# Re-packing of the feed-forward phase's SBUF so that x1 sits over the adjacency matrix, with an earlier clear and reload of x1

A Trainium2 kernel in raw Bass, reviewed for correctness before it was run.

## The reference

~~~python
import numpy as np
import jax
import jax.numpy as jnp
def _softmax(x, axis=-1):
    return jax.nn.softmax(x, axis=axis)
def _gelu(x):
    return jax.nn.gelu(x, approximate=True)
def _silu(x):
    return jax.nn.silu(x)
def _sigmoid(x):
    return jax.nn.sigmoid(x)
def _layernorm(x, axis=-1, eps=1e-05):
    m = jnp.mean(x, axis=axis, keepdims=True)
    v = jnp.var(x, axis=axis, keepdims=True)
    return (x - m) / jnp.sqrt(v + eps)
def _scatter_add(tgt, idx, src, axis=0):
    return tgt.at[idx].add(src)
def _segment_sum(src, seg, n):
    return jax.ops.segment_sum(src, seg, n)
kernel_name = 'mk_gnn_ffn_d1_gnn_r32_d83b63'
def setup_inputs(seed: int=0):
    np.random.seed(seed)
    _w = jnp.asarray
    def _rec_inputs():
        import jax
        import jax.numpy as jnp
        _gk = jax.random.key(seed)
        x = -0.0003713 + 1 * jax.random.normal(jax.random.fold_in(_gk, 1), (3125, 256), jnp.float32)
        _s = jax.random.randint(jax.random.fold_in(_gk, 2), (25000,), 0, 3125, jnp.int32)
        _d = jax.random.randint(jax.random.fold_in(_gk, 3), (25000,), 0, 3125, jnp.int32)
        _loop = jnp.arange(3125, dtype=jnp.int32)
        src = jnp.concatenate([_s, _d, _loop])
        dst = jnp.concatenate([_d, _s, _loop])
        _o = jnp.argsort(dst, stable=True)
        src = src[_o]
        dst = dst[_o]
        return (x, src, dst)
    x, src, dst = _rec_inputs()
    def _L0_gnn_setup():
        import jax, jax.numpy as jnp
        import numpy as np
        N_NODES = 50000
        N_EDGES = 25000
        D = 256
        NUM_STEPS = 6
        key = jax.random.key(seed)
        ks = jax.random.split(key, 12)
        s = 1.0 / np.sqrt(D)
        return {'node_feats': jax.random.normal(ks[0], (N_NODES, D), jnp.float32), 'W1': jax.random.normal(ks[1], (D, D), jnp.float32) * s, 'b1': jax.random.normal(ks[2], (D,), jnp.float32) * s, 'W2': jax.random.normal(ks[3], (D, D), jnp.float32) * s, 'b2': jax.random.normal(ks[4], (D,), jnp.float32) * s, 'W_ih': jax.random.normal(ks[5], (3 * D, D), jnp.float32) * s, 'b_ih': jax.random.normal(ks[6], (3 * D,), jnp.float32) * s, 'W_hh': jax.random.normal(ks[7], (3 * D, D), jnp.float32) * s, 'b_hh': jax.random.normal(ks[8], (3 * D,), jnp.float32) * s, 'src': jax.random.randint(ks[9], (N_EDGES,), 0, N_NODES, jnp.int32), 'dst': jax.random.randint(ks[10], (N_EDGES,), 0, N_NODES, jnp.int32)}
    _L0_gnn_all = _L0_gnn_setup()
    _L0_gnn_in = {k: v for k, v in _L0_gnn_all.items() if k in ('W1', 'b1', 'W2', 'b2', 'W_ih', 'b_ih', 'W_hh', 'b_hh')}
    del _L0_gnn_all
    def _L0_ffn_setup():
        import jax, jax.numpy as jnp
        import numpy as np
        D_MODEL = 256
        EXPERT_DIM = 512
        NUM_EXPERTS = 8
        TOP_K = 2
        SEQ_LEN = 64
        BATCH = 2
        key = jax.random.key(seed)
        ks = jax.random.split(key, 8)
        s = 0.02
        x = jax.random.normal(ks[0], (SEQ_LEN, BATCH, D_MODEL), dtype=jnp.float32)
        Wg = jax.random.normal(ks[1], (D_MODEL, NUM_EXPERTS), dtype=jnp.float32) * s
        bg = jax.random.normal(ks[2], (NUM_EXPERTS,), dtype=jnp.float32) * s
        bias = jnp.zeros((NUM_EXPERTS,), dtype=jnp.float32)
        W1 = jax.random.normal(ks[3], (NUM_EXPERTS, D_MODEL, EXPERT_DIM), dtype=jnp.float32) * s
        b1 = jax.random.normal(ks[4], (NUM_EXPERTS, EXPERT_DIM), dtype=jnp.float32) * s
        W2 = jax.random.normal(ks[5], (NUM_EXPERTS, EXPERT_DIM, D_MODEL), dtype=jnp.float32) * s
        b2 = jax.random.normal(ks[6], (NUM_EXPERTS, D_MODEL), dtype=jnp.float32) * s
        return {'x': x, 'Wg': Wg, 'bg': bg, 'bias': bias, 'W1': W1, 'b1': b1, 'W2': W2, 'b2': b2}
    _L0_ffn_all = _L0_ffn_setup()
    _L0_ffn_in = {k: v for k, v in _L0_ffn_all.items() if k in ('Wg', 'bg', 'bias', 'W1', 'b1', 'W2', 'b2')}
    del _L0_ffn_all
    return {'x': x, 'src': src, 'dst': dst, 'L0_gnn_W1': _L0_gnn_in['W1'], 'L0_gnn_b1': _L0_gnn_in['b1'], 'L0_gnn_W2': _L0_gnn_in['W2'], 'L0_gnn_b2': _L0_gnn_in['b2'], 'L0_gnn_W_ih': _L0_gnn_in['W_ih'], 'L0_gnn_b_ih': _L0_gnn_in['b_ih'], 'L0_gnn_W_hh': _L0_gnn_in['W_hh'], 'L0_gnn_b_hh': _L0_gnn_in['b_hh'], 'L0_ffn_Wg': _L0_ffn_in['Wg'], 'L0_ffn_bg': _L0_ffn_in['bg'], 'L0_ffn_bias': _L0_ffn_in['bias'], 'L0_ffn_W1': _L0_ffn_in['W1'], 'L0_ffn_b1': _L0_ffn_in['b1'], 'L0_ffn_W2': _L0_ffn_in['W2'], 'L0_ffn_b2': _L0_ffn_in['b2']}
def reference(x, src, dst, L0_gnn_W1, L0_gnn_b1, L0_gnn_W2, L0_gnn_b2, L0_gnn_W_ih, L0_gnn_b_ih, L0_gnn_W_hh, L0_gnn_b_hh, L0_ffn_Wg, L0_ffn_bg, L0_ffn_bias, L0_ffn_W1, L0_ffn_b1, L0_ffn_W2, L0_ffn_b2):
    import jax
    import jax.numpy as jnp
    def _L0_gnn_ref(node_feats, W1, b1, W2, b2, W_ih, b_ih, W_hh, b_hh, src, dst):
        import jax, jax.numpy as jnp
        import numpy as np
        N_NODES = 50000
        N_EDGES = 25000
        D = 256
        NUM_STEPS = 6
        n_nodes = node_feats.shape[0]
        for _ in range(NUM_STEPS):
            h = jnp.maximum(node_feats @ W1.T + b1, 0.0) @ W2.T + b2
            msg = jax.ops.segment_sum(h[src], dst, num_segments=n_nodes)
            gx = msg @ W_ih.T + b_ih
            gh = node_feats @ W_hh.T + b_hh
            xr, xz, xn = jnp.split(gx, 3, axis=-1)
            hr, hz, hn = jnp.split(gh, 3, axis=-1)
            r = jax.nn.sigmoid(xr + hr)
            z = jax.nn.sigmoid(xz + hz)
            n = jnp.tanh(xn + r * hn)
            node_feats = (1.0 - z) * n + z * node_feats
        return node_feats
    def _L0_ffn_ref(x, Wg, bg, bias, W1, b1, W2, b2):
        import jax, jax.numpy as jnp
        import numpy as np
        D_MODEL = 256
        EXPERT_DIM = 512
        NUM_EXPERTS = 8
        TOP_K = 2
        SEQ_LEN = 64
        BATCH = 2
        x_flat = x.reshape(-1, D_MODEL)
        gate_logits = x_flat @ Wg + bg + bias
        topk_vals, topk_idx = jax.lax.top_k(gate_logits, TOP_K)
        topk_w = jax.nn.softmax(topk_vals, axis=-1)
        combine = (jax.nn.one_hot(topk_idx, NUM_EXPERTS, dtype=x.dtype) * topk_w[..., None]).sum(axis=1)
        h = jax.nn.relu(jnp.einsum('td,edh->teh', x_flat, W1) + b1)
        y = jnp.einsum('teh,ehd->ted', h, W2) + b2
        out = jnp.einsum('ted,te->td', y, combine)
        return out.reshape(x.shape)
    x = x + _L0_gnn_ref(_layernorm(x, axis=-1), L0_gnn_W1, L0_gnn_b1, L0_gnn_W2, L0_gnn_b2, L0_gnn_W_ih, L0_gnn_b_ih, L0_gnn_W_hh, L0_gnn_b_hh, src, dst)
    x = x + _L0_ffn_ref(_layernorm(x, axis=-1)[None], L0_ffn_Wg, L0_ffn_bg, L0_ffn_bias, L0_ffn_W1, L0_ffn_b1, L0_ffn_W2, L0_ffn_b2)[0]
    return x
_drawn_inputs = setup_inputs
def setup_inputs(seed=0):
    import zlib
    import numpy as np
    out = dict(_drawn_inputs(seed))
    spreads = {'L0_ffn_bias': (0.0, 0.1)}
    factors = {'L0_ffn_bg': 7.317, 'L0_ffn_b1': 8.0, 'L0_ffn_b2': 6.003}
    for name, (base, spread) in spreads.items():
        noise = np.random.default_rng([zlib.crc32(name.encode()), seed]).standard_normal(out[name].shape)
        drawn = base * np.exp(spread * noise) if base else spread * noise
        out[name] = jnp.asarray(drawn.astype(out[name].dtype))
    for name, factor in factors.items():
        out[name] = (out[name] * factor).astype(out[name].dtype)
    return out
~~~

## The kernel before

This version passed the check below.

Parts that the change does not touch are left out, as marked.

~~~python
from contextlib import ExitStack
import concourse.bass as bass
from concourse import mybir
F32 = mybir.dt.float32
F32R = mybir.dt.float32r
F16 = mybir.dt.float16
F8 = mybir.dt.float8e4
I32 = mybir.dt.int32
U16 = mybir.dt.uint16
U32 = mybir.dt.uint32
ALU = mybir.AluOpType
ACT = mybir.ActivationFunctionType
AX = mybir.AxisListType
P = 128
N = 3125
D = 256
E = 53125
STEPS = 6
DT = D // P
NT = (N + P - 1) // P
NPAD = NT * P
TAIL = N - (NT - 1) * P
G3 = 3 * D
GT = G3 // P
WIN_TILES = (4, 4, 4, 4, 3, 3, 3)
NW = len(WIN_TILES)
WIN_T0 = [sum(WIN_TILES[:w]) for w in range(NW)]
WIN_COL = [t * P for t in WIN_T0]
WIN_LEN = [n * P for n in WIN_TILES]
WIN_LEN[-1] = N + N % 2 - WIN_COL[-1]
SW = 16
NSL = (N + SW - 1) // SW
GROUP = 28
RING = 4
NSL = (NSL + GROUP - 1) // GROUP * GROUP
TURNS = NSL // GROUP
ACOLS = NSL * SW
KEY = 512
NCH = (E + P - 1) // P
BE = P // 2
NB = (E + BE - 1) // BE
CG = (NB + P - 1) // P
CB = (CG + 1) // 2 * P
SLOTS = 3
TURN_SLOTS = GROUP * SLOTS
SL_T = (NSL + P - 1) // P
EXACT8 = 16
USES = (NT + 1) // 2
USE_WIN = [max(w for w in range(NW) if WIN_T0[w] <= min(2 * u + 1, NT - 1)) for u in range(USES)]
EARLY = max(u for u in range(USES) if USE_WIN[u] < NW - 1) + 1
FILL_A = sum(USE_WIN[u] < 3 for u in range(USES))
FILL_B = EARLY
RELU_BANK = [(2, 3, 0, 1)[u % 4] if u < EARLY else 2 + (u - EARLY + 1) % 2 for u in range(USES)]
GATE_OPS = 9
NX = 8
HID = 512
HT = HID // P
TILE = 512
TT = TILE // P
MAX_TILES = (2 * N + NX * (TILE - 1)) // TILE
SLOT_ROWS = (MAX_TILES + 1) * TILE
OUT_TILES = 5
LG = (NT + 3) // 4
BLOCKS = NX * HT
CHUNKS = 2 * DT * NX
LEAD = GATE_OPS
def gnn_ffn(nc, x, src, dst, W1, b1, W2, b2, W_ih, b_ih, W_hh, b_hh, Wg, bg, bias, F1, fb1, F2, fb2, out):
    stack = ExitStack()
    with stack:
        sems = {}
        def sem(name):
            if name not in sems:
                sems[name] = stack.enter_context(nc.semaphore(name))
            return sems[name]
        def allocator(scope):
            return lambda name, shape, dt: scope.enter_context(nc.sbuf_tensor(name, shape, dt))
        sb = allocator(stack)
        bank = [stack.enter_context(nc.psum_tensor(f"bank{i}", [P, 512], F32)) for i in range(8)]
        ident = sb("ident", [P, P], F32)
        tile_scope = ExitStack()
        ab = allocator(tile_scope)
        raw_scope = ExitStack()
        raw = [allocator(raw_scope)(f"raw{i}", [P, HID], F32) for i in range(4)]
        raw_scope.close()
        h_hi = ab("h_hi", [P, HT, TILE], F32R)
        h_lo = ab("h_lo", [P, HT, TILE], F32R)
        act_h = [ab(f"act_h{i}", [P, TILE], F32) for i in range(2)]
        slot_x = ab("slot_x", [P, TT, D], F32)
        slot_y = ab("slot_y", [P, TT, D], F32)
        xt_hi = ab("xt_hi", [P, DT, TILE], F32R)
        xt_lo = ab("xt_lo", [P, DT, TILE], F32R)
        out_bias = ab("out_bias", [P, NX, D], F32)
        eid = ab("eid", [P, NT, NX], F32)
# ... lines 94 to 96 left out
        hot2 = ab("hot2", [P, NT, NX], F32)
        chosen = ab("chosen", [P, NT, NX], F16)
        tile_scope.close()
        edge_scope = ExitStack()
        eb = allocator(edge_scope)
        e_tmp = eb("e_tmp", [P, CG, P], I32)
        diag = eb("diag", [P, 2, CG, P], F32)
        lim_b = eb("lim_b", [P, 2, CG * P], F32)
        block_id = eb("block_id", [P, CG * P], F32)
        mask = eb("mask", [P, CG * P], F32)
        picked = eb("picked", [P, CG, NSL * SLOTS], F32)
        edge_scope.close()
        x_hi = sb("x_hi", [P, DT, NPAD], F32R)
        x_lo = sb("x_lo", [P, DT, NPAD], F32R)
        slow_flag = sb("slow_flag", [1, 1], I32)
        gnn = ExitStack()
        gb = allocator(gnn)
        w1t = [gb(f"w1t_{p}", [P, DT, D], F32R) for p in ("hi", "lo")]
        wct = [gb(f"wct_{p}", [P, DT, G3], F32R) for p in ("hi", "lo")]
        wht = [gb(f"wht_{p}", [P, DT, G3], F32R) for p in ("hi", "lo")]
        b1_rows = gb("b1_rows", [P, D], F32R)
        ones_r = gb("ones_r", [P, P], F32R)
# ... lines 119 to 121 left out
        degree = gb("degree", [P, ACOLS], U16)
        prep = ExitStack()
        pp = allocator(prep)
        xa = pp("xa", [P, NT, D], F32)
        w1n = pp("w1n", [P, DT, D], F32)
# ... lines 127 to 129 left out
        wit = pp("wit", [P, DT, G3], F32)
        e_src = pp("e_src", [P, CG, P], I32)
        e_dst = pp("e_dst", [P, CG, P], I32)
        e_f = [pp(f"e_f{i}", [P, CG, P], F32) for i in range(3)]
        lim = pp("lim", [P, 2, CG], F32)
        prep.close()
        adj_scope = ExitStack()
        planes_scope = ExitStack()
        planes = allocator(planes_scope)("planes", [P, 2, NT, 512], F16)
        planes_scope.close()
        adj = allocator(adj_scope)("adj", [P, NT, ACOLS], F8)
        bs = ExitStack()
        bb = allocator(bs)
        key_t = bb("key_t", [P, CB], F32)
        row_t = bb("row_t", [P, CB], F32)
# ... lines 145 to 150 left out
        turn_row = bb("turn_row", [P, TURN_SLOTS], F32)
        iota_key = bb("iota_key", [P, NT * SW], F16)
        iota_row = bb("iota_row", [P, P], F16)
        slice_off = bb("slice_off", [P, NSL], F32)
        hot_key = [bb(f"hot_key{s}", [P, NT * SW], F16) for s in range(2 * SLOTS)]
        hot_row = [bb(f"hot_row{s}", [P, P], F16) for s in range(2 * SLOTS)]
        stage = [bb(f"stage{i}", [P, NT, 2 * SW], F8) for i in range(2)]
        trash = [bb(f"trash{i}", [P, NT * SW], F16) for i in range(RING)]
        over = bb("over", [P, NSL], F32)
        zero_rows = bb("zero_rows", [P, D], F32)
        bound_row = bb("bound_row", [1, 2 * 2 * P], I32)
        bound = bb("bound", [P, 2, 2], I32)
        slice_id = bb("slice_id", [P, 2], F32)
        bnd = bb("bnd", [P, 2, 2], F32)
        small = bb("small", [P, 16], F32)
        smalli = bb("smalli", [P, 16], I32)
        b1_col = bb("b1_col", [P, DT], F32)
        b2_col = bb("b2_col", [P, DT], F32)
        bih_col = bb("bih_col", [P, GT], F32)
        bhh_col = bb("bhh_col", [P, GT], F32)
        b1_diag = bb("b1_diag", [P, 2, D], F32)
        st = bb("st", [P, NT, 6], F32)
        mv = bb("mv", [P, NT, 2], F32)
        rstd = bb("rstd", [P, NT], F32)
        expo = bb("expo", [P, NT], F32)
        ones_h = bb("ones_h", [P, P], F16)
        ones_f = bb("ones_f", [P, P], F32)
        more = bb("more", [P, SL_T + 2], F32)
        minus_exact = bb("minus_exact", [P, 1], F32)
        bs.close()
        steps = ExitStack()
        ss = allocator(steps)
        r_hi = ss("r_hi", [P, NT, D], F16)
        r_lo = ss("r_lo", [P, NT, D], F16)
        m_hi = ss("m_hi", [P, DT, 512], F32R)
        m_lo = ss("m_lo", [P, DT, 512], F32R)
        gate_a = ss("gate_a", [P, 512], F32)
        gate_z = ss("gate_z", [P, 512], F32)
        x_new = ss("x_new", [P, DT, 512], F32)
        steps.close()
        adj_scope.close()
        gnn.close()
        ffn = ExitStack()
        fb = allocator(ffn)
        final = ExitStack()
        y_pair = allocator(final)("y_pair", [P, NT, 2, D], F32)
        final.close()
        logit_scope = ExitStack()
        logit_t = allocator(logit_scope)("logit_t", [NX, NPAD], F32)
        logit_scope.close()
        f1w = [fb(f"f1w_{p}", [P, DT, NX, HID], F32R) for p in ("hi", "lo")]
        f2w = [fb(f"f2w_{p}", [P, HT, NX, D], F32R) for p in ("hi", "lo")]
        x1 = fb("x1", [P, NT, D], F32)
        hid_bias = fb("hid_bias", [P, BLOCKS], F32)
        top = fb("top", [P, 6, NT], F32)
        slot_of = fb("slot_of", [P, 2, NT], U32)
        tiles_of = fb("tiles_of", [P, NX + 1], I32)
        wg = fb("wg", [P, DT, NX], F32)
        bg_b = fb("bg_b", [P, 2, NX], F32)
        hid_bias_rows = fb("hid_bias_rows", [BLOCKS, P], F32)
        wg_r = [fb(f"wg_{p}", [P, DT, NX], F32R) for p in ("hi", "lo")]
        norm2 = ExitStack()
        nb = allocator(norm2)
        ident_r = nb("ident_r", [P, P], F32R)
        st2 = nb("st2", [P, NT, 6], F32)
        mv2 = nb("mv2", [P, NT, 2], F32)
        rstd2 = nb("rstd2", [P, NT], F32)
        expo2 = nb("expo2", [P, NT], F32)
        norm2.close()
        gate = ExitStack()
        tb = allocator(gate)
        all_ones = tb("all_ones", [P, P], F16)
        before = tb("before", [P, P], F16)
        valid = tb("valid", [P, 2], F32)
        room = tb("room", [P, 2, NX], F32)
        roomi = tb("roomi", [P, NX], I32)
        gate.close()
        ffn.close()
        x1_dram = nc.dram_tensor("x1_scratch", (NPAD, D), F32, kind="Internal").ap()
        slot_in = nc.dram_tensor("slot_in", (SLOT_ROWS, D), F32, kind="Internal").ap()
        slot_out = nc.dram_tensor("slot_out", (SLOT_ROWS, D), F32, kind="Internal").ap()
        plane_dram = [nc.dram_tensor(f"plane_scratch{i}", (P, NT, ACOLS), F16, kind="Internal").ap() for i in range(2)]
        bound_dram = nc.dram_tensor("bound_scratch", (2 * P, 2), I32, kind="Internal").ap()
        inputs = sem("inputs")
        block = stack.enter_context(nc.Block())
        exact_part = [trash[i] for i in range(2)]
        EXACT_STORED = 32 * NSL + 1
        def if_slow(engine):
            engine.wait_ge(sem("slow_flag"), 1)
            slow = engine.value_load(slow_flag[0:1, 0:1], min_val=0, max_val=1)
            return slow
        def half(s, w, f):
            return s * (2 * NW) + 2 * w + f
        @block.sync
        def _(sp):
            sp.wait_ge(sem("edges_clear"), 2)
            whole = NB - 2
            full = whole // P * P
            rest = whole - full
            for buf, inp in ((e_src, src), (e_dst, dst)):
                for h in range(2):
                    e0 = h * BE
                    sp.dma_start(buf[:, 0:full // P, e0:e0 + BE], inp[e0:e0 + full * BE].rearrange("(g p e) -> p g e", p=P, e=BE)).then_inc(sem("edges"), 16)
                    e1 = full * BE + e0
                    sp.dma_start(buf[0:rest, full // P, e0:e0 + BE], inp[e1:e1 + rest * BE].rearrange("(p e) -> p e", e=BE)).then_inc(sem("edges"), 16)
                sp.dma_start(buf[rest:rest + 1, full // P, 0:E - whole * BE], inp[whole * BE:E].rearrange("(a e) -> a e", a=1)).then_inc(sem("edges"), 16)
            last = E - (NB - 1) * BE
# ... lines 258 to 273 left out
            sp.dma_start(bound_dram.rearrange("(t p) b -> p t b", p=P), bound[:]).then_inc(sem("bound_out"), 16)
            sp.wait_ge(sem("bound_out"), 16)
            sp.dma_start(bound_row[:], bound_dram.rearrange("(a p) b -> a (p b)", a=1)).then_inc(sem("bound_in"), 16)
            slow = if_slow(sp)
            with sp.If(slow > 0):
                with sp.Fori(0, NSL) as sl:
                    c0 = sp.snap(sl * SW)
                    sp.wait_ge(sem("exact_split"), sl + 1)
                    for i in range(2):
                        sp.dma_start(plane_dram[i][:, :, bass.ds(c0, SW)], exact_part[i][:].rearrange("p (q c) -> p q c", c=SW))\
                          .then_inc(sem("exact_stored"), 16)
                sp.wait_ge(sem("exact_stored"), EXACT_STORED)
                def load_planes(w):
                    n, c0 = WIN_LEN[w], WIN_COL[w]
                    for i in range(2):
                        sp.dma_start(planes[:, i, :, 0:n], plane_dram[i][:, :, c0:c0 + n]).then_inc(sem("planes_in"), 16)
                for w in range(NW):
                    load_planes(w)
                    sp.wait_ge(sem("exact_deg_sum"), w + 1)
                load_planes(0)
                with sp.Fori(0, STEPS - 1) as s:
                    for w in range(NW):
                        sp.wait_ge(sem("msg_sums"), half(s, w, 2))
                        load_planes((w + 1) % NW)
                for w in range(NW - 1):
                    sp.wait_ge(sem("msg_sums"), half(STEPS - 1, w, 2))
                    load_planes(w + 1)
            sp.wait_ge(sem("x1_clear"), 1)
            sp.dma_start(x1[:, 0:NT - 1, :], x[0:(NT - 1) * P, :].rearrange("(t p) d -> p t d", p=P)).then_inc(sem("x_again"), 16)
            sp.dma_start(x1[0:TAIL, NT - 1, :], x[(NT - 1) * P:N, :]).then_inc(sem("x_again"), 16)
            sp.dma_start(wg[:], Wg.rearrange("(t p) e -> p t e", p=P)).then_inc(sem("gate_in"), 16)
            sp.dma_start(bg_b[:, 0, :], bg.rearrange("(a e) -> a e", a=1).broadcast_to([P, NX])).then_inc(sem("gate_in"), 16)
            sp.dma_start(bg_b[:, 1, :], bias.rearrange("(a e) -> a e", a=1).broadcast_to([P, NX])).then_inc(sem("gate_in"), 16)
            sp.dma_start(hid_bias_rows[:], fb1.rearrange("e (t p) -> (e t) p", p=P)).then_inc(sem("gate_in"), 16)
            sp.wait_ge(sem("x1_sum"), USES)
            sp.dma_start(x1_dram.rearrange("(t p) d -> p t d", p=P), x1[:]).then_inc(sem("x1_out"), 16)
            sp.wait_ge(sem("logits"), 1)
            for e in range(NX):
                sp.dma_start(out_bias[:, e, :], fb2[e:e + 1, :].broadcast_to([P, D])).then_inc(sem("out_bias_in"), 16)
            for c in range(CHUNKS):
                e, k = c // 4, c % 4
                if c >= 4:
                    sp.wait_ge(sem("chunk_lo"), c - 3)
                if k < DT:
                    sp.dma_start(raw[c % 4][:], F1[e, k * P:(k + 1) * P, :]).then_inc(sem(f"chunk_in{c % 4}"), 16)
                else:
                    h0 = (k - DT) * 2 * P
                    sp.dma_start(raw[c % 4][:].rearrange("p (t d) -> p t d", t=2),
                                 F2[e, h0:h0 + 2 * P, :].rearrange("(t p) d -> p t d", p=P)).then_inc(sem(f"chunk_in{c % 4}"), 16)
            sp.wait_ge(sem("scattered"), 16 * 2 * NT)
            def load_tile(r0):
                sp.dma_start(slot_x[:], slot_in[bass.ds(r0, TILE), :].rearrange("(j p) d -> p j d", p=P)).then_inc(sem("tile_in"), 16)
            load_tile(0)
            sp.dma_start(x1[:], x1_dram.rearrange("(t p) d -> p t d", p=P)).then_inc(sem("x1_in"), 16)
            tiles = sp.value_load(tiles_of[0:1, NX:NX + 1], min_val=0, max_val=MAX_TILES)
            with sp.Fori(0, tiles) as t:
                r0 = sp.snap(t * TILE)
                r1 = sp.snap(t * TILE + TILE)
                sp.wait_ge(sem("tile_turned"), t + 1)
                load_tile(r1)
                sp.wait_ge(sem("y_ready"), 2 * t + 4)
                sp.dma_start(slot_out[bass.ds(r0, TILE), :].rearrange("(j p) d -> p j d", p=P), slot_y[:]).then_inc(sem("y_stored"), 16)
            for g in range(NT // OUT_TILES):
                t0, t1 = g * OUT_TILES, (g + 1) * OUT_TILES
                sp.wait_ge(sem("summed"), t1)
                if t1 < NT:
                    sp.dma_start(out[t0 * P:t1 * P, :].rearrange("(t p) d -> p t d", p=P), x1[:, t0:t1, :]).then_inc(sem("stored"), 16)
                else:
                    sp.dma_start(out[t0 * P:(t1 - 1) * P, :].rearrange("(t p) d -> p t d", p=P), x1[:, t0:t1 - 1, :]).then_inc(sem("stored"), 16)
                    sp.dma_start(out[(t1 - 1) * P:N, :], x1[0:TAIL, t1 - 1, :]).then_inc(sem("stored"), 16)
            sp.wait_ge(sem("stored"), 16 * (NT // OUT_TILES + 1))
        INPUTS = 16 * 8
        @block.gpsimd
        def _(pool):
            pool.memset(ones_f[:], 1.0).then_inc(sem("ones_ready"), 1)
            pool.memset(e_src[:], -1).then_inc(sem("edges_clear"), 1)
            pool.memset(e_dst[:], 0).then_inc(sem("edges_clear"), 1)
            pool.memset(zero_rows[:], 0.0).then_inc(sem("zero_rows"), 1)
            pool.memset(xa[:, NT - 1, :], 0.0).then_inc(sem("xa_clear"), 1)
            pool.memset(ident[:], 0.0).then_inc(sem("p0"), 1)
            pool.wait_ge(sem("p0"), 1)
            pool.affine_select(out=ident[:], in_=ident[:], compare_op=ALU.not_equal, fill=1.0, base=0,
                               pattern=[[-1, P]], channel_multiplier=1).then_inc(sem("ident_ready"), 1)
            pool.iota(block_id[:], [[1, CG * P]], base=0, channel_multiplier=0, allow_small_or_imprecise_dtypes=True).then_inc(sem("iotas"), 1)
            pool.iota(slice_id[:], [[P, 2]], base=0, channel_multiplier=1, allow_small_or_imprecise_dtypes=True).then_inc(sem("iotas"), 1)
            pool.iota(iota_key[:], [[1, NT * SW]], base=0, channel_multiplier=0, allow_small_or_imprecise_dtypes=True).then_inc(sem("iotas"), 1)
            pool.iota(iota_row[:], [[1, P]], base=0, channel_multiplier=0, allow_small_or_imprecise_dtypes=True).then_inc(sem("iotas"), 1)
            pool.iota(slice_off[:], [[KEY, NSL]], base=0, channel_multiplier=0, allow_small_or_imprecise_dtypes=True).then_inc(sem("iotas"), 1)
            pool.iota(slot_id[:], [[2, SLOTS]], base=0, channel_multiplier=0, allow_small_or_imprecise_dtypes=True).then_inc(sem("iotas"), 1)
            pool.iota(part_id[:], [[P, CG]], base=0, channel_multiplier=1, allow_small_or_imprecise_dtypes=True).then_inc(sem("iotas"), 1)
            pool.memset(minus_exact[:], -float(EXACT8)).then_inc(sem("stage_free"), 2)
            pool.memset(expo[:], -0.5).then_inc(sem("p0"), 1)
            pool.wait_ge(sem("p0"), 2)
            pool.wait_ge(sem("var_ready"), 1)
            pool.tensor_tensor(rstd[:], rstd[:], expo[:], ALU.pow).then_inc(sem("rstd_ready"), 1)
            with pool.Fori(0, TURNS) as i:
                for b in range(GROUP):
                    if b % 2:
                        pool.wait_ge(sem("stage_full"), GROUP * i + (b + 1 + RING))
                        pool.tensor_copy(adj[:].bitcast(U32)[:, :, bass.ds(i * (GROUP * SW // 4) + (b - 1) * SW // 4, 2 * SW // 4)],
                                         stage[b // 2 % 2][:].bitcast(U32)).then_inc(sem("stage_free"), 1)
            slow = if_slow(pool)
            with pool.If(slow > 0):
                with pool.Fori(0, NSL) as sl:
                    pool.wait_ge(sem("exact_hi"), sl + 2)
                    pool.tensor_tensor(exact_part[1][:], exact_sum[:], exact_part[0][:], ALU.subtract).then_inc(sem("exact_split"), 1)
            pool.wait_ge(sem("state_lo"), NW * (STEPS + 1))
            pool.memset(x1[:, NT - 1, :], 0.0).then_inc(sem("x1_clear"), 1)
            pool.memset(expo2[:], -0.5).then_inc(sem("p0"), 1)
            pool.wait_ge(sem("p0"), 3)
            pool.wait_ge(sem("var_ready"), 2)
            pool.tensor_tensor(rstd2[:], rstd2[:], expo2[:], ALU.pow).then_inc(sem("rstd_ready"), 1)
            pool.wait_ge(sem("logits"), 1)
            pool.iota(eid[:], [[0, NT], [1, NX]], base=0, channel_multiplier=0, allow_small_or_imprecise_dtypes=True).then_inc(sem("iotas"), 1)
            pool.memset(before[:], 1.0)
            pool.memset(all_ones[:], 1.0)
            pool.memset(valid[:], 1.0).then_inc(sem("p0"), 1)
            pool.wait_ge(sem("p0"), 4)
            pool.affine_select(out=before[:], in_=before[:], compare_op=ALU.is_gt, fill=0.0, base=0,
                               pattern=[[1, P]], channel_multiplier=-1).then_inc(sem("iotas"), 1)
            pool.affine_select(out=valid[:], in_=valid[:], compare_op=ALU.is_gt, fill=0.0, base=TAIL,
                               pattern=[[0, 2]], channel_multiplier=-1).then_inc(sem("iotas"), 1)
            pool.wait_ge(sem("slots_zero"), 32)
            pool.wait_ge(sem("slot_of"), 1)
            for t in range(NT):
                n = TAIL if t == NT - 1 else P
                for k in range(2):
                    pool.indirect_dma_start(slot_in[:], bass.IndirectOffsetOnAxis(ap=slot_of[0:n, k, t:t + 1], axis=0),
                                            x1[0:n, t, :], None).then_inc(sem("scattered"), 16)
            tiles = pool.value_load(tiles_of[0:1, NX:NX + 1], min_val=0, max_val=MAX_TILES)
            pool.wait_ge(sem("y_stored"), tiles * 16 + 1)
            pool.tensor_tensor(valid[:, 1:2], valid[:, 0:1], valid[:, 0:1], ALU.mult).then_inc(sem("experts_done"), 1)
            pool.wait_ge(sem("experts_done"), 1)
            for t in range(NT):
                n = TAIL if t == NT - 1 else P
                for k in range(2):
                    pool.indirect_dma_start(y_pair[0:n, t, k, :], None, slot_out[:],
                                            bass.IndirectOffsetOnAxis(ap=slot_of[0:n, k, t:t + 1], axis=0)).then_inc(sem(f"gathered{t // 2}"), 16)
        def chunk_dst(c):
            e, k = c // 4, c % 4
            if k < DT:
                return [w[:, k, e, :] for w in f1w]
            return [w[:, 2 * (k - DT):2 * (k - DT) + 2, e, :] for w in f2w]
        @block.vector
        def _(dve):
# ... lines 419 to 489 left out
            link(v.scalar_tensor_tensor(small[:, 4:6], small[:, 0:2], 16.0, small[:, 2:4], ALU.mult, ALU.add))
            link(v.tensor_scalar(smalli[:, 0:2], small[:, 4:6].bitcast(I32), 0xFF << 23, None, ALU.bitwise_and))
            link(v.tensor_scalar(smalli[:, 0:2], smalli[:, 0:2], float(20 << 23), None, ALU.max))
            link(v.tensor_scalar(smalli[:, 2:4], smalli[:, 0:2], -1.0, float(268 << 23), ALU.mult, ALU.add))
# ... lines 494 to 549 left out
            for u in range(USES):
                m = min(2, NT - 2 * u) * P
                dve.wait_ge(sem("xt_hi"), u + 1)
                ins = v.tensor_tensor(x_lo[:, :, 2 * P * u:2 * P * u + m],
                                      bank[6 + u % 2][:, 0:DT * m].rearrange("p (t n) -> p t n", t=DT),
                                      x_hi[:, :, 2 * P * u:2 * P * u + m].bitcast(F32), ALU.subtract)
                ins.then_inc(*((sem("xt_lo"), 1) if u < USES - 1 else (sem("state_lo"), NW)))
            dve.wait_ge(sem("slot_tables"), 1)
            with dve.Fori(0, TURNS) as i:
# ... lines 559 to 614 left out
            def gates(s, w, f):
# ... lines 616 to 645 left out
                op(v.tensor_tensor(xn, xn, a, ALU.add))
            def state_lo(s, w):
                n, c0 = WIN_LEN[w], WIN_COL[w]
                dve.wait_ge(sem("state_hi"), NW * s + w + 1)
                v.tensor_tensor(x_lo[:, :, c0:c0 + n], x_new[:, :, 0:n], x_hi[:, :, c0:c0 + n].bitcast(F32), ALU.subtract)\
                 .then_inc(sem("state_lo"), 1)
            for u in range(FILL_B):
                relu_lo(u, u)
            with dve.Fori(0, STEPS) as s:
                for u in range(FILL_B, USES):
                    relu_lo(USES * s + u, u)
                msg_lo(s, 0)
                for w in range(1, NW):
# ... lines 659 to 661 left out
                    gates(s, w - 1, 1)
                    state_lo(s, w - 1)
                msg_lo(s, NW - 1)
                for u in range(FILL_A):
# ... lines 666 to 669 left out
                gates(s, NW - 1, 1)
                state_lo(s, NW - 1)
            dve.wait_ge(sem("state_lo"), NW * (STEPS + 1))
            dve.wait_ge(sem("relu_lo"), USES * STEPS + FILL_B)
            v.tensor_copy(ident_r[:], ident[:]).then_inc(sem("ident_r"), 1)
            dve.wait_ge(sem("x_again"), 32)
            for u in range(USES):
                m = min(2, NT - 2 * u)
                dve.wait_ge(sem("rows"), u + 1)
                xs = x1[:, 2 * u:2 * u + m, :].rearrange("p t d -> p (t d)")
                v.tensor_tensor(xs, xs, bank[u % 2][:, 0:m * D], ALU.add).then_inc(sem("x1_sum"), 1)
            dve.wait_ge(sem("x1_sum"), USES)
            for t in range(NT):
                last = v.bn_stats(st2[:, t, :], x1[:, t, :])
            link(last)
            for t in range(NT):
                last = v.bn_aggr(mv2[:, t, :], st2[:, t, :])
            link(last)
            v.tensor_scalar(rstd2[:], mv2[:, :, 1], 1e-5, None, ALU.add).then_inc(sem("var_ready"), 1)
            dve.wait_ge(sem("gate_in"), 64)
            link(v.tensor_copy(wg_r[0][:], wg[:]))
# ... lines 691 to 695 left out
            for t in range(NT):
                v.tensor_scalar(x1[:, t, :], x1[:, t, :], mv2[:, t, 0:1], rstd2[:, t:t + 1], ALU.subtract, ALU.mult)\
                 .then_inc(sem("x1_norm"), 1)
            for u in range(USES):
# ... lines 700 to 723 left out
            v.tensor_tensor(top[:, 2, :], top[:, 1, :], top[:, 0, :], ALU.subtract).then_inc(sem("top_diff"), 1)
            link(v.tensor_scalar(hot1[:, NT - 1, :], hot1[:, NT - 1, :], valid[:, 0:1], None, ALU.mult))
            link(v.tensor_scalar(hot2[:, NT - 1, :], hot2[:, NT - 1, :], valid[:, 0:1], None, ALU.mult))
            v.tensor_tensor(chosen[:], hot1[:], hot2[:], ALU.add).then_inc(sem("chosen"), 1)
            dve.wait_ge(sem("top_exp"), 1)
# ... lines 729 to 734 left out
            for t in range(1, NT):
                link(v.tensor_tensor(cand[:, t, :], cand[:, t - 1, :], per[:, 1, t - 1, :], ALU.add))
            link(v.tensor_tensor(room[:, 0, :], cand[:, NT - 1, :], per[:, 1, NT - 1, :], ALU.add))
            link(v.tensor_scalar(room[:, 0, :], room[:, 0, :], float(TILE - 1), None, ALU.add))
            link(v.tensor_copy(roomi[:], room[:, 0, :]))
            link(v.tensor_scalar(tiles_of[:, 0:NX], roomi[:], TILE.bit_length() - 1, None, ALU.arith_shift_right))
            link(v.tensor_copy(room[:, 0, :], tiles_of[:, 0:NX]))
            link(v.tensor_reduce(room[:, 1, NX - 1:NX], room[:, 0, :], AX.X, ALU.add))
            v.tensor_copy(tiles_of[:, NX:NX + 1], room[:, 1, NX - 1:NX]).then_inc(sem("tiles_of"), 1)
            link(v.memset(room[:, 1, 0:1], 0.0))
            for e in range(1, NX):
# ... lines 746 to 752 left out
            for c in range(CHUNKS):
                dve.wait_ge(sem("chunk_hi"), c + 1)
                hi, lo = chunk_dst(c)
                src_ = raw[c % 4][:] if c % 4 < DT else raw[c % 4][:].rearrange("p (t d) -> p t d", t=2)
                v.tensor_tensor(lo, src_, hi.bitcast(F32), ALU.subtract).then_inc(sem("chunk_lo"), 1)
            def split_tile(turn):
                dve.wait_ge(sem("xt_hi2"), turn)
# ... lines 760 to 766 left out
            for e in range(NX):
                tiles = dve.value_load(tiles_of[0:1, e:e + 1], min_val=0, max_val=MAX_TILES)
                with dve.If(tiles > 0):
                    with dve.Fori(0, tiles):
                        n = dve.snap(done)
                        for h in range(HT):
                            i = e * HT + h
                            dve.wait_ge(sem("h_hi"), HT * n + (h + 1))
                            v.tensor_scalar(act_h[h % 2][:], bank[h][:], hid_bias[:, i:i + 1], 0.0, ALU.add, ALU.max).then_inc(sem("h_relu"), 1)
                            dve.wait_ge(sem("h_relu"), HT * n + (h + 1))
                            v.tensor_tensor(h_lo[:, h, :], act_h[h % 2][:], h_hi[:, h, :].bitcast(F32), ALU.subtract).then_inc(sem("h_lo"), 1)
                        split_tile(n + 2)
# ... lines 779 to 785 left out
            for t in range(NT):
                m = TAIL if t == NT - 1 else P
                if t % 2 == 0:
                    dve.wait_ge(sem(f"gathered{t // 2}"), 32 * min(2, NT - t))
                v.scalar_tensor_tensor(x1[0:m, t, :], y_pair[0:m, t, 0, :], top[0:m, 4, t:t + 1], x1[0:m, t, :], ALU.mult, ALU.add).then_inc(sem("first_summed"), 1)
                dve.wait_ge(sem("first_summed"), t + 1)
                v.scalar_tensor_tensor(x1[0:m, t, :], y_pair[0:m, t, 1, :], top[0:m, 5, t:t + 1], x1[0:m, t, :], ALU.mult, ALU.add).then_inc(sem("summed"), 1)
        @block.scalar
        def _(act):
# ... lines 795 to 834 left out
            def msg_hi(s, w):
# ... lines 836 to 838 left out
                for f in range(DT):
                    act.wait_ge(sem("msg_sums"), half(s, w, f) + 1)
                    a.activation(m_hi[:, f, 0:n], bank[2 * (w % 2) + f][:, 0:n], ACT.Copy).then_inc(sem("msg_hi"), 1)
            def gates(s, w, f):
# ... lines 843 to 875 left out
            def logit_rows(g):
                n = min(4, NT - 4 * g) * P
                act.wait_ge(sem("logits_t"), g + 1)
                a.activation(logit_t[:, g * 4 * P:g * 4 * P + n], bank[6 + g % 2][0:NX, 0:n], ACT.Copy).then_inc(sem("logit_rows"), 1)
            for u in range(USES):
                m = min(2, NT - 2 * u) * P
# ... lines 882 to 890 left out
            for c in range(CHUNKS):
                act.wait_ge(sem(f"chunk_in{c % 4}"), 16 * (c // 4 + 1))
                hi, lo = chunk_dst(c)
                src_ = raw[c % 4][:] if c % 4 < DT else raw[c % 4][:].rearrange("p (t d) -> p t d", t=2)
                a.activation(hi, src_, ACT.Copy).then_inc(sem("chunk_hi"), 1)
            act.wait_ge(sem("chunk_lo"), CHUNKS)
            def tile_hi(turn):
# ... lines 898 to 905 left out
            for e in range(NX):
                tiles = act.value_load(tiles_of[0:1, e:e + 1], min_val=0, max_val=MAX_TILES)
                with act.If(tiles > 0):
                    with act.Fori(0, tiles):
                        n = act.snap(done)
                        act.wait_ge(sem("y_sums"), 2 * n + 2)
                        for h in range(HT):
                            i = e * HT + h
                            act.wait_ge(sem("h_sums"), HT * n + (h + 1))
                            a.activation(h_hi[:, h, :], bank[h][:], ACT.Relu, bias=hid_bias[:, i:i + 1]).then_inc(sem("h_hi"), 1)
                        tile_hi(n + 2)
                        act.reg_add(done, done, 1)
        @block.tensor
        def _(pe):
# ... lines 920 to 1010 left out
            pe.wait_ge(sem("stage_free"), NSL // 2 + 2)
            pe.wait_ge(sem("state_lo"), NW)
            for w in range(NW):
                if w >= 4:
# ... lines 1015 to 1051 left out
            def relu_sum(t, u):
# ... lines 1053 to 1056 left out
                if not isinstance(t, int) and RELU_BANK[u] < 2 and before_it < 0:
                    pe.wait_ge(sem("msg_lo"), half(t, 0, 0))
                pe.wait_ge(sem("state_lo"), NW * t + USE_WIN[u] + 1)
                o = bank[RELU_BANK[u]]
                for k in range(m):
# ... lines 1062 to 1069 left out
            def messages(s, w, f, q0, q1, exact):
# ... lines 1071 to 1079 left out
                if q1 == NT:
                    last.then_inc(sem("msg_sums"), 1)
            def gates(s, w, f):
                n, c0 = WIN_LEN[w], WIN_COL[w]
# ... lines 1084 to 1132 left out
            with pe.If(slow < 1):
                all_steps(False)
            pe.wait_ge(sem("state_lo"), NW * (STEPS + 1))
            pe.wait_ge(sem("ident_r"), 1)
            pe.wait_ge(sem("relu_lo"), USES * STEPS + FILL_B)
            for u in range(USES):
                m = min(2, NT - 2 * u)
# ... lines 1140 to 1184 left out
            mm(bank[6][:, 0:NT * NX], before[:], sel, start=True, stop=True, skip_group_check=True)
            mm(bank[6][:, NT * NX:2 * NT * NX], all_ones[:], sel, start=False, stop=True, skip_group_check=True).then_inc(sem("earlier"), 1)
            def turn_tile(turn):
                pe.wait_ge(sem("tile_in"), 16 * turn)
# ... lines 1189 to 1194 left out
            for name, n in (("h_lo", HT), ("y_sums", 2), ("y_ready", 2), ("y_stored", 1)):
                mm(bank[5][:, 0:2], all_ones[:], before[:, 0:2], start=True, stop=True).then_inc(sem(name), n)
            turn_tile(1)
            done = pe.alloc_register("pe_tiles")
            pe.reg_mov(done, 0)
            pe.wait_ge(sem("chunk_lo"), CHUNKS)
            for e in range(NX):
                tiles = pe.value_load(tiles_of[0:1, e:e + 1], min_val=0, max_val=MAX_TILES)
                with pe.If(tiles > 0):
                    with pe.Fori(0, tiles):
                        n = pe.snap(done)
                        pe.wait_ge(sem("xt_split"), 2 * n + 2)
                        for h in range(HT):
                            pe.wait_ge(sem("h_lo"), HT * n + (h + 1))
                            k = 0
                            for t in range(DT):
# ... lines 1211 to 1216 left out
                        for j in range(TT):
                            for h in range(HT):
                                if j == 0:
                                    pe.wait_ge(sem("h_lo"), HT * n + (HT + h + 1))
                                for k, (hs, ws) in enumerate(((h_hi, f2w[0]), (h_lo, f2w[0]), (h_hi, f2w[1]))):
                                    last = mm(bank[6 + j // 2][:, (j % 2) * D:(j % 2 + 1) * D], hs[:, h, j * P:(j + 1) * P], ws[:, h, e, :],
# ... lines 1223 to 1226 left out
_INS = ["x", "src", "dst"] + ["L0_gnn_" + n for n in ("W1", "b1", "W2", "b2", "W_ih", "b_ih", "W_hh", "b_hh")] \
    + ["L0_ffn_" + n for n in ("Wg", "bg", "bias", "W1", "b1", "W2", "b2")]
def kernel(**inputs):
# ... lines 1230 to 1234 left out
    for name in _INS:
        a = _np.ascontiguousarray(inputs[name])
        arrays[f"in_{name}"] = a
        args.append(nc.dram_tensor(f"in_{name}", a.shape, mybir.dt.from_np(a.dtype), kind="ExternalInput").ap())
    args.append(nc.dram_tensor("out_0", (N, D), F32, kind="ExternalOutput").ap())
# ... lines 1240 to 1243 left out
~~~

## The change

After the last message sums nothing reads `adj`, yet the reload of `x` into `x1` waited for the whole last state update because `x1` lay over the step buffers. The change re-orders the feed-forward allocations so that `f1w_hi` and the small tensors cover the GRU weights and `degree`, a pad fills the rest, and `x1` falls inside `adj`. GpSimd then clears the tail tile of `x1` once `msg_sums` reaches its final count, so the reload overlaps the last gates. The small parameter loads wait for the final `state_lo`, because they now lie over live step data.

~~~diff
--- before.py
+++ after.py
@@ -59,8 +59,9 @@
 TT = TILE // P
 MAX_TILES = (2 * N + NX * (TILE - 1)) // TILE
 SLOT_ROWS = (MAX_TILES + 1) * TILE
 OUT_TILES = 5
+X1_GAP = 64
 LG = (NT + 3) // 4
 BLOCKS = NX * HT
 CHUNKS = 2 * DT * NX
 LEAD = GATE_OPS
@@ -191,41 +192,37 @@
         adj_scope.close()
         gnn.close()
         ffn = ExitStack()
         fb = allocator(ffn)
-        final = ExitStack()
-        y_pair = allocator(final)("y_pair", [P, NT, 2, D], F32)
-        final.close()
-        logit_scope = ExitStack()
-        logit_t = allocator(logit_scope)("logit_t", [NX, NPAD], F32)
-        logit_scope.close()
-        f1w = [fb(f"f1w_{p}", [P, DT, NX, HID], F32R) for p in ("hi", "lo")]
-        f2w = [fb(f"f2w_{p}", [P, HT, NX, D], F32R) for p in ("hi", "lo")]
-        x1 = fb("x1", [P, NT, D], F32)
+        f1w_hi = fb("f1w_hi", [P, DT, NX, HID], F32R)
         hid_bias = fb("hid_bias", [P, BLOCKS], F32)
         top = fb("top", [P, 6, NT], F32)
         slot_of = fb("slot_of", [P, 2, NT], U32)
         tiles_of = fb("tiles_of", [P, NX + 1], I32)
         wg = fb("wg", [P, DT, NX], F32)
         bg_b = fb("bg_b", [P, 2, NX], F32)
         hid_bias_rows = fb("hid_bias_rows", [BLOCKS, P], F32)
         wg_r = [fb(f"wg_{p}", [P, DT, NX], F32R) for p in ("hi", "lo")]
-        norm2 = ExitStack()
-        nb = allocator(norm2)
-        ident_r = nb("ident_r", [P, P], F32R)
-        st2 = nb("st2", [P, NT, 6], F32)
-        mv2 = nb("mv2", [P, NT, 2], F32)
-        rstd2 = nb("rstd2", [P, NT], F32)
-        expo2 = nb("expo2", [P, NT], F32)
-        norm2.close()
-        gate = ExitStack()
-        tb = allocator(gate)
-        all_ones = tb("all_ones", [P, P], F16)
-        before = tb("before", [P, P], F16)
-        valid = tb("valid", [P, 2], F32)
-        room = tb("room", [P, 2, NX], F32)
-        roomi = tb("roomi", [P, NX], I32)
-        gate.close()
+        ident_r = fb("ident_r", [P, P], F32R)
+        st2 = fb("st2", [P, NT, 6], F32)
+        mv2 = fb("mv2", [P, NT, 2], F32)
+        rstd2 = fb("rstd2", [P, NT], F32)
+        expo2 = fb("expo2", [P, NT], F32)
+        all_ones = fb("all_ones", [P, P], F16)
+        before = fb("before", [P, P], F16)
+        valid = fb("valid", [P, 2], F32)
+        room = fb("room", [P, 2, NX], F32)
+        roomi = fb("roomi", [P, NX], I32)
+        fb("below_adj", [P, X1_GAP], F32)
+        x1 = fb("x1", [P, NT, D], F32)
+        final = ExitStack()
+        y_pair = allocator(final)("y_pair", [P, NT, 2, D], F32)
+        final.close()
+        logit_scope = ExitStack()
+        logit_t = allocator(logit_scope)("logit_t", [NX, NPAD], F32)
+        logit_scope.close()
+        f1w = [f1w_hi, fb("f1w_lo", [P, DT, NX, HID], F32R)]
+        f2w = [fb(f"f2w_{p}", [P, HT, NX, D], F32R) for p in ("hi", "lo")]
         ffn.close()
         x1_dram = nc.dram_tensor("x1_scratch", (NPAD, D), F32, kind="Internal").ap()
         slot_in = nc.dram_tensor("slot_in", (SLOT_ROWS, D), F32, kind="Internal").ap()
         slot_out = nc.dram_tensor("slot_out", (SLOT_ROWS, D), F32, kind="Internal").ap()
@@ -300,8 +297,9 @@
                     load_planes(w + 1)
             sp.wait_ge(sem("x1_clear"), 1)
             sp.dma_start(x1[:, 0:NT - 1, :], x[0:(NT - 1) * P, :].rearrange("(t p) d -> p t d", p=P)).then_inc(sem("x_again"), 16)
             sp.dma_start(x1[0:TAIL, NT - 1, :], x[(NT - 1) * P:N, :]).then_inc(sem("x_again"), 16)
+            sp.wait_ge(sem("state_lo"), NW * (STEPS + 1))
             sp.dma_start(wg[:], Wg.rearrange("(t p) e -> p t e", p=P)).then_inc(sem("gate_in"), 16)
             sp.dma_start(bg_b[:, 0, :], bg.rearrange("(a e) -> a e", a=1).broadcast_to([P, NX])).then_inc(sem("gate_in"), 16)
             sp.dma_start(bg_b[:, 1, :], bias.rearrange("(a e) -> a e", a=1).broadcast_to([P, NX])).then_inc(sem("gate_in"), 16)
             sp.dma_start(hid_bias_rows[:], fb1.rearrange("e (t p) -> (e t) p", p=P)).then_inc(sem("gate_in"), 16)
@@ -376,10 +374,11 @@
             with pool.If(slow > 0):
                 with pool.Fori(0, NSL) as sl:
                     pool.wait_ge(sem("exact_hi"), sl + 2)
                     pool.tensor_tensor(exact_part[1][:], exact_sum[:], exact_part[0][:], ALU.subtract).then_inc(sem("exact_split"), 1)
+            pool.wait_ge(sem("msg_sums"), DT * NW * STEPS)
+            pool.memset(x1[:, NT - 1, :], 0.0).then_inc(sem("x1_clear"), 1)
             pool.wait_ge(sem("state_lo"), NW * (STEPS + 1))
-            pool.memset(x1[:, NT - 1, :], 0.0).then_inc(sem("x1_clear"), 1)
             pool.memset(expo2[:], -0.5).then_inc(sem("p0"), 1)
             pool.wait_ge(sem("p0"), 3)
             pool.wait_ge(sem("var_ready"), 2)
             pool.tensor_tensor(rstd2[:], rstd2[:], expo2[:], ALU.pow).then_inc(sem("rstd_ready"), 1)
~~~

## The check

The check is the build for the chip, then a run in the instruction-level simulator with its race detector on. The run must end, and the outputs must be finite and agree with the reference within bounds. The ways it can end:

A. it passes
B. a data race: two accesses to the same memory (SBUF, PSUM or DRAM) that nothing orders, a PSUM bank conflict among them
C. a semaphore race: a wait that different increments can meet, or an increment or clear that is not ordered with a wait and can change what the wait sees
D. deadlock or hang: instructions wait on each other for ever, whether the build finds the cycle, the simulator stops, or the run times out
E. NaN or inf turns up in an output or on the way
F. wrong values: finite, but they differ from the reference by more than the check allows
G. a read of memory that was never written or still holds another tile's data, or an access out of bounds
H. the build refuses the kernel: no space, an operand or instruction that the hardware rules do not allow, or a check of the builder such as low-precision accumulation
I. the chip stops the program with an error

## The review, before the run

Offsets are bytes per partition from the end of `slow_flag`, where both `gnn` and `ffn` begin.

**x1 against `degree` (least trusted).** The visible `gnn` tensors before `adj` are `w1t` 4096, `wct` 12288, `wht` 12288, `b1_rows` 1024, `ones_r` 512 and `degree` 6272. That is 36480, plus three allocation lines that are not shown.
- The new `ffn` tensors before `x1` total 36884 unpadded, including `below_adj` at 256. With 32-byte rounding they total 37056.
- `x1` therefore clears `degree` if the hidden lines hold at most about 400 to 576 bytes. Gate-bias and degree-coefficient columns such as `[P, GT]` take 24 to 32 bytes each, which fits easily.
- A hidden `[P, G3]` row tensor would break this. The x reload would then overwrite the end of `degree` while the last gates may still read it. An explicit pad suggests the distance was worked out.

**x1 against `adj` and `planes`.** `x1` ends near 62656, and `adj` ends near 115000, so the step buffers are untouched.
- The gate is `pool.wait_ge(sem("msg_sums"), DT * NW * STEPS)`, which is 84. `half(5, 6, 1) + 1` is 70 + 12 + 1 + 1 = 84, the last increment of the last window.
- TensorE finishes matmuls in order, so earlier reads of `adj` are covered. Slow-path plane loads are consumed by the same sums.
- A partial message sum for a seventh step would escape this wait. The old `x1` lay over `r_lo` under only the final `state_lo`, so such reads would probably have raced there as well. That version passed.

**Reload order.** The tail memset raises `x1_clear`, SP waits for it before both x DMAs, and DVE waits for `x_again` 32. This is safe.

**Small tensors over `degree`.**
- `wg`, `bg_b` and `hid_bias_rows` follow the new `sp.wait_ge(sem("state_lo"), NW * (STEPS + 1))`. The count is 7 + 42 = 49.
- The `expo2` memset still follows the same wait on GpSimd.
- `ident_r` follows `state_lo` and `relu_lo` on DVE, and `st2` and `mv2` come later on DVE.
- `before`, `all_ones` and `valid` follow `logits`.
- The final `state_lo` depends on the gate results through `x_new` and `x_hi`, so reads of `degree` have ended.

**`logit_t` over `f1w_lo`.** The weight chunks load after `sp.wait_ge(sem("logits"), 1)`. The low parts follow `chunk_hi`, so the logit reads are over.

**`y_pair` over `f1w_lo` and part of `f2w_hi`.** The gathers follow the full `y_stored` count. That comes after `y_ready` and `y_sums`, so the last reads of `f2w` are done. `x1` is disjoint from `y_pair`.

**Late weights over step buffers.** `f2w` now reaches past the end of `steps`. It is written only after `logits`, and DVE has passed the last `state_lo` and `relu_lo` by then.

**Space.** The base is 512 + 2 × 25600 + 32 = 51744. `ffn` with 32-byte rounding is 37056 + 25600 + 32768 + 65536 = 160960, for a total of 212704. The Trainium skill's SBUF page gives about 208 KiB usable, which is 212992. It fits with little to spare, so a further small reservation or coarser rounding could matter.

**Semaphores and hangs.** No increment was added. `msg_sums` comes only from TensorE and `state_lo` only from DVE. The sums do not depend on the later GpSimd work, and SP's new wait needs nothing that SP issues afterwards.

**Shapes and numerics.** Tensor shapes and dtypes are unchanged, and `f1w` is still a hi/lo pair for `chunk_dst`. The memset covers the tail partitions of `x1` that the DMA does not write. `below_adj` is never read. The arithmetic is untouched.

Chances: A 77%, B 12%, C 1%, D 1%, E 1%, F 1%, G 1%, H 5%, I 1%.

Forecast: A.

## The result

The version passed the check.

## An earlier try

An earlier version of this change failed with a data race:

~~~text
RaceCondition: Single-core race (core 0)
WRITE(x1) without proper synchronization with prior op READ(degree) which is DVE instruction #2337, but this WRITE is only synchronized with DVE instructions through #2327. The current op is SDMA packets on HWDGE queue of SP (qSPDynamicHW) engines 0,1,2,3,4,5,6,7,8,9,10,11,12,13,14,15 (#26 on engine 0).
Prior Instruction I-2267 : DVE TensorScalarPtr wait:S[gate_ops]>=R[DVE_tmp_2264] out=[dt.float32@gate_a_set:[[512, 128], [1, 384]]] in=[dt.uint16@degree_set+2432:[[3136, 128], [1, 384]], dt.float32@deg_w_set+5:[[6, 128], [1, 1]], dt.float32@gate_a_set:[[512, 128], [1, 384]]] op0=AluOpType.mult reverse0=False op1=AluOpType.add reverse1=False apply_transpose=False is_tensor_scalar_addr=False is_scalar_tensor_tensor=True is_tensor_tensor_scan=False negate_second_output=False  update:S[gate_ops]++1
Current Instruction I-200 :  SP DMACopy wait:S[x1_clear]>=1 out=[dt.float32@x1_set:[[6400, 128], [256, 24], [1, 256]]] in=[dt.float32@in_x_set:[[256, 128], [32768, 24], [1, 256]]] queue=qSPDynamicHW mode=Copy oob_is_err=True cce_op=AluOpType.bypass single_packet=False ant_dge_precooked=True  update:S[x_again]+=16
~~~

From that version to this one:

~~~diff
--- before.py
+++ after.py
@@ -54,19 +54,19 @@
 GATE_OPS = 9
 NX = 8
 HID = 512
 HT = HID // P
 TILE = 512
 TT = TILE // P
 MAX_TILES = (2 * N + NX * (TILE - 1)) // TILE
 SLOT_ROWS = (MAX_TILES + 1) * TILE
 OUT_TILES = 5
-X1_GAP = 256
+X1_GAP = 64
 LG = (NT + 3) // 4
 BLOCKS = NX * HT
 CHUNKS = 2 * DT * NX
 LEAD = GATE_OPS
 def gnn_ffn(nc, x, src, dst, W1, b1, W2, b2, W_ih, b_ih, W_hh, b_hh, Wg, bg, bias, F1, fb1, F2, fb2, out):
     stack = ExitStack()
     with stack:
         sems = {}
         def sem(name):
@@ -196,44 +196,38 @@
         f1w_hi = fb("f1w_hi", [P, DT, NX, HID], F32R)
         hid_bias = fb("hid_bias", [P, BLOCKS], F32)
         top = fb("top", [P, 6, NT], F32)
         slot_of = fb("slot_of", [P, 2, NT], U32)
         tiles_of = fb("tiles_of", [P, NX + 1], I32)
         wg = fb("wg", [P, DT, NX], F32)
         bg_b = fb("bg_b", [P, 2, NX], F32)
         hid_bias_rows = fb("hid_bias_rows", [BLOCKS, P], F32)
         wg_r = [fb(f"wg_{p}", [P, DT, NX], F32R) for p in ("hi", "lo")]
+        ident_r = fb("ident_r", [P, P], F32R)
+        st2 = fb("st2", [P, NT, 6], F32)
+        mv2 = fb("mv2", [P, NT, 2], F32)
+        rstd2 = fb("rstd2", [P, NT], F32)
+        expo2 = fb("expo2", [P, NT], F32)
+        all_ones = fb("all_ones", [P, P], F16)
+        before = fb("before", [P, P], F16)
+        valid = fb("valid", [P, 2], F32)
+        room = fb("room", [P, 2, NX], F32)
+        roomi = fb("roomi", [P, NX], I32)
         fb("below_adj", [P, X1_GAP], F32)
         x1 = fb("x1", [P, NT, D], F32)
         final = ExitStack()
         y_pair = allocator(final)("y_pair", [P, NT, 2, D], F32)
         final.close()
         logit_scope = ExitStack()
         logit_t = allocator(logit_scope)("logit_t", [NX, NPAD], F32)
         logit_scope.close()
         f1w = [f1w_hi, fb("f1w_lo", [P, DT, NX, HID], F32R)]
         f2w = [fb(f"f2w_{p}", [P, HT, NX, D], F32R) for p in ("hi", "lo")]
-        norm2 = ExitStack()
-        nb = allocator(norm2)
-        ident_r = nb("ident_r", [P, P], F32R)
-        st2 = nb("st2", [P, NT, 6], F32)
-        mv2 = nb("mv2", [P, NT, 2], F32)
-        rstd2 = nb("rstd2", [P, NT], F32)
-        expo2 = nb("expo2", [P, NT], F32)
-        norm2.close()
-        gate = ExitStack()
-        tb = allocator(gate)
-        all_ones = tb("all_ones", [P, P], F16)
-        before = tb("before", [P, P], F16)
-        valid = tb("valid", [P, 2], F32)
-        room = tb("room", [P, 2, NX], F32)
-        roomi = tb("roomi", [P, NX], I32)
-        gate.close()
         ffn.close()
         x1_dram = nc.dram_tensor("x1_scratch", (NPAD, D), F32, kind="Internal").ap()
         slot_in = nc.dram_tensor("slot_in", (SLOT_ROWS, D), F32, kind="Internal").ap()
         slot_out = nc.dram_tensor("slot_out", (SLOT_ROWS, D), F32, kind="Internal").ap()
         plane_dram = [nc.dram_tensor(f"plane_scratch{i}", (P, NT, ACOLS), F16, kind="Internal").ap() for i in range(2)]
         bound_dram = nc.dram_tensor("bound_scratch", (2 * P, 2), I32, kind="Internal").ap()
         inputs = sem("inputs")
         block = stack.enter_context(nc.Block())
         exact_part = [trash[i] for i in range(2)]
~~~

## Which parts matter

Each of these was run through the same check:

- the change without its part at lines 304 to 304 (from `sp.dma_start(wg[:], Wg.rearrange("(t p) e -> p t e", p=P)).then_inc(se`) of the kernel before: passed the check
- the change without its part at lines 380 to 381 (from `pool.wait_ge(sem("state_lo"), NW * (STEPS + 1))`) of the kernel before: passed the check

## Why

**`x1` against `degree`.** The final message sums do not order the last gates. They run on TensorE, while DVE still has gate work to do, and that work reads `degree`. The earlier try decides this. Its `WRITE(x1)` waited only on `S[x1_clear]>=1` and met a `READ(degree)` ten DVE instructions beyond the synchronized point. The read starts at `degree_set+2432`, and 19 × 128 = 2432 makes it window 5.

The two layouts can be counted in bytes per partition from the start of `gnn`, assuming rounding to 32 bytes. Let h be the bytes of the other small tensors before `degree`, among them presumably the six-column `deg_w`.

- `degree` spans 30208 + h to 36480 + h. The reported read covers 35072 + h to 35840 + h.
- In the earlier try `x1` began at 34560 + 1024 = 35584, below the end of both ranges.
- In this version 2240 bytes of `ident_r` to `roomi` come first and the pad is 256, so `x1` begins at 37056.

`x1` is therefore clear of `degree` if h is at most 576, and the pass agrees. Without any pad `x1` would begin at 36800. Whether that is enough depends on h and was not run.

**The bytes that `x1` gave up.** The tensors now over the end of `degree` are written late. The `expo2` memset follows `pool.wait_ge(sem("state_lo"), NW * (STEPS + 1))`, which is 49. `ident_r` follows the same wait on DVE, and `st2`, `mv2` and `rstd2` come after it there. `before`, `all_ones` and `valid` follow `logits`. Moving the `expo2` memset above that wait would put a write over columns of `degree` that belong to window 6 or, for a larger h, to window 5; this was not run.

**`x1` against `adj`.** `x1` ends at 62656, inside `adj`, which reaches 114880 + h. The gate `pool.wait_ge(sem("msg_sums"), DT * NW * STEPS)` is 84, and `half(5, 6, 1) + 1` is also 84. A smaller count would let the clear run before the last sums. With the old order, `state_lo` before the memset, the check also passed. The earlier gate is thus not needed for correctness; it lets the reload start sooner.

**The small loads.** `wg`, `bg_b` and `hid_bias_rows` lie at 33792 to 34432, over columns of `degree` below 2112. The check passed without SP's new `state_lo` wait, so another order suffices there. A likely one is that the loads already follow the final sums through `x1_clear`. Before its last message sums TensorE waits in its gates of window 5 for DVE's `gate_ops`, so the sums should follow DVE's gates of windows 3 and 4. The earlier report places the synchronized point near window 5's gates, which fits. This chain is inferred.

**Overlays inside the new order.** `logit_t` and `y_pair` now start where `f1w_lo` starts. The weight chunks load after `sp.wait_ge(sem("logits"), 1)`, and the gathers follow the full `y_stored` count.

**Space.** By the same rounding the phase ends at 212704 bytes, against about 208 KiB (212992) usable in the Trainium skill's SBUF page. The build accepted it.

**Not settled.** The exact h, the chain that covers the small loads, and the slow path, whose `planes` also lie under `x1`, if these inputs do not set `slow_flag`. No run above shows how much time the change saves.

## On a chip

A simulator pass leaves open the speed gained, and whether F32R and activation arithmetic on the chip stay within the same bounds; nothing shown settles either. The reload's ordering should carry over: DVE waits for `x_again` 32, the full total of its two DMAs, and the Trainium skill's DMA page says that only the full increment means the data has landed.

## The review in hindsight

The forecast was right, and the review gave its least trust to the right place. The deciding step was the byte count that put `x1` at 37056 against the end of `degree` at 36480 plus a few small tensors. It was joined to the remark that the reload could "overwrite the end of `degree` while the last gates may still read it". The earlier try failed by exactly that mechanism, with `x1` at 35584.

The review also rightly tied the 84 on `msg_sums` to reads of `adj`, and weighed reads of `degree` separately.

One point can be taken further. For the small loads it rightly cited the new `sp.wait_ge(sem("state_lo"), NW * (STEPS + 1))`. The run without that line passed, so the wait is not what the check depends on. Working out which columns of `degree` those three tensors cover, and which windows read them, would have suggested that the existing chain through `x1_clear` may be enough.

## What to carry to other kernels

When a buffer is moved so that it can be written earlier, list every tensor whose bytes it now covers and check the new wait against the last read and the last write of each one. A count that proves TensorE has finished does not by itself order reads on another engine; it reaches those reads just as far as TensorE's own waits had followed them. Compute the start and end of both ranges in bytes: here 35584 raced with a tensor ending at 36480 or later, and 37056 did not. Fill the bytes that are still being read with tensors written only after the later wait.
